# A change to a kernel

A Trainium2 kernel in raw Bass. Each change is traced through the code before it is run; then its result is given, and at the end why.

## The inputs

From the reference program:

~~~python
kernel_name = 'mk_conv_preact_d2_conv_nchw256_f65ef7'
~~~

The reference program's inputs, by name, type and shape:

~~~text
x: float32 [2, 256, 64, 64]
L0_conv_qkv_w: float32 [768, 256]
L0_conv_height_rel: float32 [127, 64]
L0_conv_width_rel: float32 [127, 64]
L1_conv_to_seq_w: float32 [256, 256]
L1_conv_to_seq_b: float32 [256]
L1_conv_in_proj_w: float32 [1024, 256]
L1_conv_conv_w: float32 [512, 4]
L1_conv_conv_b: float32 [512]
L1_conv_x_proj_w: float32 [48, 512]
L1_conv_dt_proj_w: float32 [512, 16]
L1_conv_dt_proj_b: float32 [512]
L1_conv_A_log: float32 [512, 16]
L1_conv_D: float32 [512]
L1_conv_out_proj_w: float32 [256, 512]
L1_conv_from_seq_w: float32 [256, 256]
L1_conv_from_seq_b: float32 [256]
~~~

## The kernel

This version passes the check below. Parts that the changes do not touch are left out, as marked.

~~~python
from contextlib import ExitStack
import concourse.bass as bass
from concourse import mybir
F32 = mybir.dt.float32
F32R = mybir.dt.float32r
ALU = mybir.AluOpType
ACT = mybir.ActivationFunctionType
AX = mybir.AxisListType
BATCH, C, HH, WW = 2, 256, 64, 64
L = HH * WW
P = 128
KT = C // P
EPS = 1e-5
HEADS, D = 4, 64
SCALE = float(D) ** -0.5
QB = 512
NB = L // QB
QT = QB // P
NKT = L // P
GK = 2
NG = NKT // GK
# ... lines 22 to 29 stand in the diff
NC = L // T
GN_STATS, GN_SCALE = KT * (L // 512) + KT, 5
GN_DVE = GN_STATS + GN_SCALE + KT
def stand_apart(e, passed):
    e.sem_inc(passed, 1)
def gn_stats(nc, e, base, xn, s, t):
    for k in range(KT):
        for j in range(L // 512):
            nc.vector.bn_stats(t["st"][:, k, j, :], xn[:, k, j * 512:(j + 1) * 512]).then_inc(s["gn_dve"], 1)
    e.wait_ge(s["gn_dve"], base + GN_STATS - KT)
    stand_apart(e, t["passed"])
    for k in range(KT):
        nc.vector.bn_aggr(t["mv"][:, k, :], t["st"][:, k, :, :].rearrange("p a b -> p (a b)")).then_inc(s["gn_dve"], 1)
def gn_scale(nc, role, e, base, n, s, t):
    done = base + GN_STATS
    if role == "vector":
        e.wait_ge(s["gn_pe"], 2 * n + 1)
        nc.vector.tensor_copy(t["mg"][:, :, :], t["gps"][:, 0:2 * KT].rearrange("p (k m) -> p k m", k=KT)).then_inc(s["gn_dve"], 1)
        e.wait_ge(s["gn_dve"], done + 1)
        nc.vector.tensor_tensor(t["df"][:, :], t["mv"][:, :, 0], t["mg"][:, :, 0], ALU.subtract).then_inc(s["gn_dve"], 1)
# ... lines 50 to 52 left out
        nc.vector.scalar_tensor_tensor(out=t["va"][:, :], in0=t["gps"][:, 0:KT], scalar=EPS, in1=t["mg"][:, :, 1],
# ... lines 54 to 57 left out
    elif role == "tensor":
        e.wait_ge(s["gn_dve"], done)
        nc.tensor.matmul(t["gps"][:, 0:2 * KT], t["gavg"][:, :], t["mv"][:, :, :].rearrange("p k m -> p (k m)"),
                         start=True, stop=True).then_inc(s["gn_pe"], 1)
        e.wait_ge(s["gn_dve"], done + 3)
        nc.tensor.matmul(t["gps"][:, 0:KT], t["gavg"][:, :], t["sq"][:, :], start=True, stop=True).then_inc(s["gn_pe"], 1)
# ... lines 64 to 66 left out
def gn_tiles(sb, layer):
    return {"st": sb(layer + "_gn_stats", [P, KT, L // 512, 6]), "mv": sb(layer + "_gn_meanvar", [P, KT, 2]),
            "mg": sb(layer + "_gn_group", [P, KT, 2]), "df": sb(layer + "_gn_diff", [P, KT]), "sq": sb(layer + "_gn_square", [P, KT]),
            "va": sb(layer + "_gn_var", [P, KT]), "sd": sb(layer + "_gn_sd", [P, KT]), "rs": sb(layer + "_gn_rstd", [P, KT])}
def attention_layer(nc, x, x1, w_qk, w_v, height_rel, width_rel, key_hot, pos_hot, identity, group_mean):
    with ExitStack() as ctx:
        def sb(name, shape, dt=F32):
            return ctx.enter_context(nc.sbuf_tensor(name, shape, dt))
        def sem(name):
            return ctx.enter_context(nc.semaphore(name))
        xn = sb("a_xn", [P, KT, L])
# ... lines 78 to 80 left out
        v_hl = sb("a_v_hl", [P, NKT, P], F32R)
        q_all = sb("a_q", [D, L])
        w_all = sb("a_w", [P, L], F32R)
        m_hi = sb("a_m_hi", [P, 2, QB], F32R)
        m_lo = sb("a_m_lo", [P, 2, QB], F32R)
        m_pos = sb("a_m_pos", [P, 2, 2, QB], F32R)
        q_blk = sb("a_q_blk", [D, QB])
        probs = sb("a_probs", [P, 2, GK, QB])
        p_hi = sb("a_p_hi", [P, 4, GK, QB], F32R)
# ... lines 90 to 96 stand in the diff
        gavg = sb("a_gavg", [P, P])
        col_max = sb("a_col_max", [P, QT, HH])
        row_sum = sb("a_row_sum", [P, QT, HH])
        q_max = sb("a_q_max", [P, QT])
        r_less = sb("a_r_less", [P, QT, 3 * D])
        rh = sb("a_rh", [P, QT, 66])
        ones = sb("a_ones", [P, D])
        weighed = sb("a_weighed", [D, QB])
        rec = sb("a_rec", [P, QT])
# ... lines 106 to 108 left out
        sc = ctx.enter_context(nc.psum_tensor("a_scores", [P, 2, GK, QB], F32))
        mx = ctx.enter_context(nc.psum_tensor("a_mx", [P, 2, 512], F32))
        oa = ctx.enter_context(nc.psum_tensor("a_oa", [P, QB], F32))
        mi = ctx.enter_context(nc.psum_tensor("a_mi", [P, 512], F32))
        t["gps"] = mi
        rh_ps = mx[:, 0, 0:QT * 66].rearrange("p (t r) -> p t r", t=QT)
        s = {n: sem("a_" + n) for n in ("gn_dve", "gn_pe", "gn_act")}
        const_in, x_in, wh_in = (sem("a_" + n) for n in ("const_in", "x_in", "wh_in"))
        res_in, x1_out = ([sem(f"a_{n}{k}") for k in range(2)] for n in ("res_in", "x1_out"))
        ones_set, hot_in = sem("a_ones_set"), sem("a_hot_in")
        passed = t["passed"] = sem("a_passed")
        proj_mm, prep_act, prep_dve, prep_pool = (sem("a_" + n) for n in ("proj_mm", "prep_act", "prep_dve", "prep_pool"))
# ... lines 121 to 123 left out
                                    "hi_act", "lo_dve"))
        score_mm, exp_act, lo_p, sum_pool, pv_mm, half_dve, oa_read, total_mm, rec_dve, spread_mm, norm_dve, out_pool = (
            sem("a_" + n) for n in ("score_mm", "exp_act", "lo_p", "sum_pool", "pv_mm", "half_dve", "oa_read", "total_mm",
                                    "rec_dve", "spread_mm", "norm_dve", "out_pool"))
        EXP0, LO0, SUM0 = 4, 2, 2
        def exp_count(B, g, which):
            return EXP0 + 2 * (B * NG + g) + which
        MAX_COUNT = (0, 2, 2, 3, 2, 3, 3, 3, 3, 3, 3, 3, 2, 0, 0, 0)
# ... lines 132 to 138 stand in the diff
            body(0, 0, 0, 2)
            body(0, 1, 1, 2)
            with e.Fori(1, NB // 2 - 1) as ii:
                body(ii, 0, 2, 2)
                body(ii, 1, 2, 2)
            body(NB // 2 - 1, 0, 2, 1)
            body(NB // 2 - 1, 1, 2, 0)
# ... lines 146 to 152 stand in the diff
                sp.wait_ge(proj_mm, b * (HEADS * PREP_UNITS))
                sp.dma_start(xn[:, :, :], x[bass.ds(b, 1), :, :].rearrange("o (k p) l -> (o p) k l", p=P)).then_inc(x_in, 16)
                with sp.Fori(0, HEADS) as h:
                    H = b * HEADS + h
                    sp.wait_ge(proj_mm, H * PREP_UNITS)
                    for k in range(KT):
# ... lines 159 to 164 stand in the diff
                                     .rearrange("o c l -> (o c) l")).then_inc(res_in[i % 2], 16)
            for k in range(2):
                sp.wait_ge(x1_out[k], 8 * BATCH * HEADS * NB)
        @block.gpsimd
        def _(pool):
            pool.dma_start(pos[:, :], pos_hot).then_inc(hot_in, 16)
            pool.dma_start(k_pos[D:P, :], key_hot).then_inc(hot_in, 16)
            nc.gpsimd.memset(ones[:, :], 1.0).then_inc(ones_set, 1)
            nc.gpsimd.memset(r_less[:, :, 0:D], 0.0).then_inc(ones_set, 1)
            pool.sem_inc(sum_pool, SUM0)
            def q_low(H, i, sl, sums_done):
                B = H * NB + i
                pool.wait_ge(sum_pool, SUM0 + sums_done)
                pool.wait_ge(first_act, 3 * B + 2)
                stand_apart(pool, passed)
                nc.gpsimd.tensor_tensor(m_lo[0:D, sl, :], q_all[:, bass.ds(i * QB, QB)], m_hi[0:D, sl, :], ALU.subtract).then_inc(blk_pool, 1)
                pool.wait_ge(blk_pool, B + 1)
            with pool.Fori(0, BATCH) as b:
                with pool.Fori(0, HEADS) as h:
                    H = b * HEADS + h
                    for c in range(NCH):
                        pool.wait_ge(prep_act, H * PREP_ACT + 2 * c + 1)
                        stand_apart(pool, passed)
                        nc.gpsimd.tensor_copy(k_pos[0:D, c * 512:(c + 1) * 512], k_hl[0:D, c * 512:(c + 1) * 512]).then_inc(prep_pool, 1)
                    q_low(H, 0, 0, H * NB * NG)
                    def finish(done, i, sl):
                        pool.wait_ge(norm_dve, done)
                        pool.wait_ge(res_in[sl], H * (8 * NB) + 8 * (i - sl) + 16)
                        stand_apart(pool, passed)
                        nc.gpsimd.tensor_tensor(x_res[:, sl, :], weighed[:, :], x_res[:, sl, :], ALU.add).then_inc(out_pool, 1)
                        pool.wait_ge(out_pool, done)
                        pool.dma_start(x1[bass.ds(b, 1), bass.ds(h * D, D), bass.ds(i * QB, QB)].rearrange("o c l -> (o c) l"),
                                       x_res[:, sl, :]).then_inc(x1_out[sl], 16)
                    def body(ii, sl, before, after):
                        i = 2 * ii + sl
                        B = H * NB + i
                        for g in range(1, NG):
                            pool.wait_ge(exp_act, exp_count(B, g, 1))
                            if g == 1:
                                if before:
                                    pool.wait_ge(total_mm, B - 1)
                                nc.gpsimd.tensor_tensor(p_sum[:, sl, :, :], probs[:, 0, :, :], probs[:, 1, :, :],
                                                        ALU.add).then_inc(sum_pool, 2)
                                if after:
                                    q_low(H, i + 1, 1 - sl, B * NG + 2)
                            else:
                                pool.wait_ge(sum_pool, SUM0 + B * NG + g)
                                nc.gpsimd.tensor_tensor(p_sum[:, sl, :, :], p_sum[:, sl, :, :], probs[:, g % 2, :, :],
                                                        ALU.add).then_inc(sum_pool, 1)
# ... lines 214 to 219 left out
        def _(act):
            act.sem_inc(exp_act, EXP0)
            def first_operands(H, i, sl):
                blk = bass.ds(i * QB, QB)
                act.wait_ge(rh_mm, H * NB + i)
                nc.scalar.activation(q_blk[:, :], q_all[:, blk], ACT.Copy).then_inc(first_act, 1)
                nc.scalar.activation(m_hi[0:D, sl, :], q_all[:, blk], ACT.Copy).then_inc(first_act, 1)
                nc.scalar.activation(m_hi[D:P, sl, :], w_all[D:P, blk], ACT.Copy).then_inc(first_act, 1)
            def other_operand(i, sl, n):
                blk = bass.ds(i * QB, QB)
                dst, src = ((m_lo[D:P, sl, :], q_all[:, blk]), (m_pos[0:D, sl, 0, :], w_all[0:D, blk]),
                            (m_pos[0:D, sl, 1, :], w_all[0:D, blk]))[n]
                nc.scalar.activation(dst, src, ACT.Copy).then_inc(blk_act, 1)
            with act.Fori(0, BATCH) as b:
                gn_scale(nc, "scalar", act, b * GN_DVE, b, s, t)
                with act.Fori(0, HEADS) as h:
                    H = b * HEADS + h
                    for u in range(NCH):
                        act.wait_ge(proj_mm, H * PREP_UNITS + u + 1)
                        cols = slice(u * 512, (u + 1) * 512)
                        nc.scalar.activation(k_hl[0:D, cols], unit_bank(u)[0:D, :], ACT.Copy, scale=SCALE).then_inc(prep_act, 1)
                        nc.scalar.activation(q_all[:, cols], unit_bank(u)[D:P, :], ACT.Copy).then_inc(prep_act, 1)
                    for u in range(8, 16):
                        act.wait_ge(proj_mm, H * PREP_UNITS + u + 1)
                        nc.scalar.activation(w_all[D:P, :].rearrange("p (y x) -> p x y", x=WW)[:, 8 * (u - 8):8 * (u - 7), :],
                                             unit_bank(u)[D:P, :].rearrange("p (x y) -> p x y", x=8), ACT.Copy).then_inc(prep_act, 1)
                    act.wait_ge(prep_act, H * PREP_ACT + 24)
                    first_operands(H, 0, 0)
# ... lines 248 to 266 stand in the diff
                        for g in range(NG):
                            act.wait_ge(score_mm, B * NG + g + 1)
                            act.wait_ge(lo_p, LO0 + B * NG + g - 1)
                            act.wait_ge(sum_pool, SUM0 + B * NG + g - 1)
                            nc.scalar.activation(probs[:, g % 2, :, :], sc[:, g % 2, :, :], ACT.Exp).then_inc(exp_act, 1)
                            nc.scalar.activation(p_hi[:, g % 4, :, :], sc[:, g % 2, :, :], ACT.Exp).then_inc(exp_act, 1)
                            if after and 1 <= g <= 3:
                                other_operand(i + 1, 1 - sl, g - 1)
                            if after and g == R_HI_AT:
                                r_hi(B + 1, 1 - sl)
                            if after == 2 and g == NG - 1:
# ... lines 278 to 280 left out
        def _(dve):
            dve.sem_inc(lo_p, LO0)
            with dve.Fori(0, BATCH) as b:
                dve.wait_ge(x_in, 16 * b + 16)
                gn_stats(nc, dve, b * GN_DVE, xn, s, t)
                gn_scale(nc, "vector", dve, b * GN_DVE, b, s, t)
                for k in range(KT):
                    nc.vector.tensor_scalar(xn[:, k, :], xn[:, k, :], t["mg"][:, k, 0:1], t["rs"][:, k:k + 1],
                                            ALU.subtract, ALU.mult).then_inc(s["gn_dve"], 1)
                with dve.Fori(0, HEADS) as h:
                    H = b * HEADS + h
                    for u in range(NCH):
                        dve.wait_ge(prep_act, H * PREP_ACT + 2 * u + 1)
                        cols = slice(u * 512, (u + 1) * 512)
                        nc.vector.scalar_tensor_tensor(out=k_hl[D:P, cols], in0=unit_bank(u)[0:D, :], scalar=SCALE,
                                                       in1=k_hl[0:D, cols], op0=ALU.mult, op1=ALU.subtract).then_inc(prep_dve, 1)
                    for u in range(8, 16):
                        dve.wait_ge(prep_act, H * PREP_ACT + 8 + u + 1)
                        hi, lo = (w_all[r, :].rearrange("p (y x) -> p x y", x=WW)[:, 8 * (u - 8):8 * (u - 7), :]
                                  for r in (slice(D, P), slice(0, D)))
                        nc.vector.tensor_tensor(lo, unit_bank(u)[D:P, :].rearrange("p (x y) -> p x y", x=8), hi,
                                                ALU.subtract).then_inc(prep_dve, 1)
# ... lines 303 to 305 left out
                    def column_max(B, ks):
                        for k in ks:
                            qt, c = divmod(k, NCH)
                            dve.wait_ge(mx_mm, B * (QT * NCH) + k + 1)
                            nc.vector.tensor_reduce(col_max[:, qt, c * 8:(c + 1) * 8],
                                                    mx[:, k % 2, :].rearrange("p (y x) -> p y x", x=WW), AX.X, ALU.max).then_inc(mx_red, 1)
                    def less_max(B):
                        dve.wait_ge(rh_dve, B + 1)
                        dve.wait_ge(mx_red, B * (QT * NCH) + QT * NCH)
                        for half in range(2):
                            r = slice(half * D, half * D + D)
                            nc.vector.tensor_tensor(row_sum[r, :, :], rh[r, :, 1 - half:1 - half + HH], col_max[r, :, :], ALU.add).then_inc(sum_dve, 1)
# ... lines 318 to 320 left out
                        for half in range(2):
                            r = slice(half * D, half * D + D)
                            for kh in range(2):
                                c0 = 1 - half + kh * 32
                                nc.vector.tensor_tensor(r_less[r, :, D + kh * D:2 * D + kh * D].rearrange("p t (a y) -> p t a y", a=2),
                                                        rh[r, :, c0:c0 + 32].unsqueeze(2).to_broadcast([D, QT, 2, 32]),
                                                        q_max[r, :].unsqueeze(2).unsqueeze(3).to_broadcast([D, QT, 2, 32]),
                                                        ALU.subtract).then_inc(rp_dve, 1)
                    def r_lo(B, sl):
                        dve.wait_ge(hi_act, B + 1)
                        nc.vector.tensor_tensor(m_pos[96:P, sl, :, :], mx[96:P, :, :], m_pos[96:P, sl, :, :], ALU.subtract).then_inc(lo_dve, 1)
                    def low_probs(B, g):
                        dve.wait_ge(exp_act, exp_count(B, g, 2))
                        nc.vector.tensor_tensor(p_lo[:, g % 4, :, :], probs[:, g % 2, :, :], p_hi[:, g % 4, :, :],
                                                ALU.subtract).then_inc(lo_p, 1)
                    def take_weighed(done):
                        dve.wait_ge(pv_mm, done * NG)
# ... lines 338 to 340 left out
                        nc.vector.tensor_tensor(weighed[:, :], oa[0:D, :], weighed[:, :], ALU.add).then_inc(oa_read, 1)
                    def invert_totals(done):
                        dve.wait_ge(total_mm, done)
                        nc.vector.reciprocal(rec[:, :], mi[:, 0:QT]).then_inc(rec_dve, 1)
                    def normalise(done):
                        dve.wait_ge(spread_mm, done)
                        dve.wait_ge(oa_read, done)
                        nc.vector.tensor_tensor(weighed[:, :], weighed[:, :], mi[0:D, :], ALU.mult).then_inc(norm_dve, 1)
# ... lines 349 to 365 stand in the diff
                        for g in range(NG):
                            if before and g == TAKE_AT:
                                take_weighed(B)
                            if after and g == HEIGHT_COPY_AT:
                                height_copy(B + 1)
                            if after:
                                column_max(B + 1, MAX_AT[g])
                            if after and g == R_LO_AT:
# ... lines 374 to 376 left out
                            elif before:
                                low_probs(B - 1, NG - 1)
# ... lines 379 to 384 left out
                        if not after:
                            low_probs(B, NG - 1)
# ... lines 387 to 390 left out
        @block.tensor
        def _(pe):
            pe.wait_ge(const_in, 16 * N_CONST)
            pe.wait_ge(hot_in, 32)
            pe.wait_ge(ones_set, 2)
            with pe.Fori(0, BATCH) as b:
                gn_scale(nc, "tensor", pe, b * GN_DVE, b, s, t)
                pe.wait_ge(s["gn_dve"], b * GN_DVE + GN_DVE)
# ... lines 399 to 411 stand in the diff
                            mm = nc.tensor.matmul(unit_bank(u), w_head[:, k, :, :].rearrange("p a d -> p (a d)"),
                                                  xn[:, k, u * 512:(u + 1) * 512], start=(k == 0), stop=(k == KT - 1))
                        mm.then_inc(proj_mm, 1)
                    pe.wait_ge(prep_act, H * PREP_ACT + 16)
                    for u in range(8, 16):
                        bank_free(u)
                        stand_apart(pe, passed)
                        for j in range(8):
                            xq = (u - 8) * 8 + j
# ... lines 421 to 433 stand in the diff
                        for qt in range(QT):
                            win = hrel[:, bass.ds(WW - 2 - 2 * qt - i * YQ, HH + 1)]
                            mm = nc.tensor.matmul(rh_ps[:, qt, 0:HH + 1], q_blk[:, qt * P:(qt + 1) * P], win, start=True, stop=True)
                        mm.then_inc(rh_mm, 1)
                    def max_scores(B, sl, k):
                        qt, c = divmod(k, NCH)
                        if k == 0:
                            pe.wait_ge(first_act, 3 * B + 3)
                            pe.wait_ge(rh_dve, B + 1)
                        elif k >= 2:
                            pe.wait_ge(mx_red, B * (QT * NCH) + k - 1)
                        nc.tensor.matmul(mx[:, k % 2, :], m_hi[:, sl, qt * P:(qt + 1) * P], k_pos[:, c * 512:(c + 1) * 512],
                                         start=True, stop=True).then_inc(mx_mm, 1)
                    def turn(B):
                        pe.wait_ge(rp_dve, 4 * B + 4)
                        for half in range(2):
                            for qt in range(QT):
                                mm = nc.tensor.transpose(mx[:, half, qt * P:(qt + 1) * P], r_less[:, qt, half * D:half * D + P], ident[:, :])
                        mm.then_inc(tr_mm, 1)
                    def scores(B, g, j, sl):
                        kt = g * GK + j
                        keys = slice(kt * P, (kt + 1) * P)
                        half, kp = divmod(kt, NKT // 2)
# ... lines 457 to 460 left out
                        mm = nc.tensor.matmul(sc[:, g % 2, j, :], pos[:, kp * P:(kp + 1) * P], m_pos[:, sl, half, :],
                                              start=False, stop=True)
                        if j == GK - 1:
                            mm.then_inc(score_mm, 1)
                    def weigh(B, g, part):
# ... lines 466 to 469 left out
                        else:
                            pe.wait_ge(lo_p, LO0 + B * NG + g + 1)
                        for j in range(GK):
                            kt = g * GK + j
                            mm = nc.tensor.matmul(oa[:, :], v_hl[:, kt, :], (p_hi, p_lo)[part][:, g % 4, j, :],
                                                  start=(kt == 0 and part == 0), stop=(kt == NKT - 1 and part == 1))
                        if part == 1:
                            mm.then_inc(pv_mm, 1)
                    def totals(done, sl):
                        pe.wait_ge(sum_pool, SUM0 + done * NG)
                        pe.wait_ge(norm_dve, done - 1)
                        for qt in range(QT):
                            for j in range(GK):
                                mm = nc.tensor.matmul(mi[:, qt:qt + 1], p_sum[:, sl, j, qt * P:(qt + 1) * P], ones[:, 0:1],
                                                      start=(j == 0), stop=(j == GK - 1))
                        mm.then_inc(total_mm, 1)
                    def spread(done):
                        pe.wait_ge(rec_dve, done)
                        for qt in range(QT):
                            mm = nc.tensor.matmul(mi[0:D, qt * P:(qt + 1) * P], rec[:, qt:qt + 1].to_broadcast([P, D]), ident[:, :],
                                                  start=True, stop=True)
# ... lines 491 to 509 stand in the diff
                        pe.wait_ge(lo_dve, B + 1)
                        pe.wait_ge(blk_act, B * BLK_ACT + BLK_ACT)
                        pe.wait_ge(blk_pool, B + 1)
                        stand_apart(pe, passed)
                        for g in range(NG):
                            ks = list(MAX_AT[g]) if after else []
                            def one_max():
                                if ks:
                                    max_scores(B + 1, 1 - sl, ks.pop(0))
                            if not before and g == 1:
                                pe.wait_ge(prep_dve, H * PREP_DVE + PREP_DVE)
                                stand_apart(pe, passed)
# ... lines 522 to 538 left out
                        if not after:
                            for g in (NG - 3, NG - 2, NG - 1):
# ... lines 541 to 545 left out
def mamba_layer(nc, x1, out, w_to, b_to, w_in, conv_w, conv_b, w_x, w_dt, b_dt, a_log, d_skip, w_out, w_from, b_from,
                identity, group_mean, pick):
    with ExitStack() as ctx:
        def sb(name, shape, dt=F32):
            return ctx.enter_context(nc.sbuf_tensor(name, shape, dt))
        def sem(name):
            return ctx.enter_context(nc.semaphore(name))
        x_in_t = sb("m_x_in", [P, KT, T])
        x_res = sb("m_x_res", [P, KT, T])
        seq = sb("m_seq", [P, KT, T])
# ... lines 556 to 566 left out
        RING = 4
        ring = sb("m_ring", [P, RING, DB, T])
        state = sb("m_state", [P, DB, NS])
        o_in = sb("m_o_in", [P, KT, T])
        s_to, s_in = sb("m_w_to", [P, KT, C]), sb("m_w_in", [P, KT, 2 * DI])
        s_x, s_dt = sb("m_w_x", [P, DB, 5 * NS]), sb("m_w_dt", [5 * NS, DI])
        s_out, s_from = sb("m_w_out", [P, DB, C]), sb("m_w_from", [P, KT, C])
        s_bto, s_bfrom = sb("m_b_to", [P, KT]), sb("m_b_from", [P, KT])
        s_cw, s_cb, s_bdt, s_d = sb("m_conv_w", [P, DB, DC]), sb("m_conv_b", [P, DB]), sb("m_b_dt", [P, DB]), sb("m_d", [P, DB])
        a_exp, a_neg = sb("m_a_exp", [P, DB, NS]), sb("m_a_neg", [P, DB, NS])
        ident, gavg = sb("m_ident", [P, P]), sb("m_gavg", [P, P])
        s_pick = sb("m_pick", [2 * 2 * NS, 2 * NS, P], F32R)
        tiles = [gn_tiles(sb, f"m{b}") for b in range(BATCH)]
        log_e, low_e = y, u_conv
        xn_all = ring[:, :, :, :].rearrange("p r k t -> p (r k t)").rearrange("p (k l) -> p k l", k=KT)
        yp = ctx.enter_context(nc.psum_tensor("m_yp", [P, DB, T], F32))
        wk = ctx.enter_context(nc.psum_tensor("m_wk", [P, 4, T], F32))
        s = {n: sem("m_" + n) for n in ("gn_dve", "gn_pe", "gn_act")}
        passed = sem("m_passed")
        GN_BASE = [b * (GN_STATS + GN_SCALE) for b in range(BATCH)]
        for t in tiles:
            t["gavg"], t["gps"], t["passed"] = gavg, yp[:, 0, :], passed
        const_in, hot_in, all_in, xc_in, res_in, out_out = (
            sem("m_" + n) for n in ("const_in", "hot_in", "all_in", "xc_in", "res_in", "out_out"))
        wk_mm, wk_act, wk_dve = sem("m_wk_mm"), sem("m_wk_act"), sem("m_wk_dve")
        x_norm, halo, conv, act_u, act_z, dt_act = (sem("m_" + n) for n in ("x_norm", "halo", "conv", "act_u", "act_z", "dt_act"))
        v_act, e_act, log_act, one_dve, low_pool, sum_dve, delta_dve, du_dve = (
            sem("m_" + n) for n in ("v_act", "e_act", "log_act", "one_dve", "low_pool", "sum_dve", "delta_dve", "du_dve"))
        a_act, a_dve, state0 = sem("m_a_act"), sem("m_a_dve"), sem("m_state0")
        da_act, dbu, scan, st_dve, hc_done, y_mm, yd_dve, y_pool = (
            sem("m_" + n) for n in ("da_act", "dbu", "scan", "st_dve", "hc_done", "y_mm", "yd_dve", "y_pool"))
        NCHUNK = BATCH * NC
        FRONT = {1: ["SEQ0", "SEQ1"], 3: ["U0"], 4: ["U1"], 5: ["U2", "U3"], 6: ["Z0", "Z1"], 7: ["Z2"], 8: ["Z3"], 9: ["XD"], 10: ["DT0", "DT1"], 11: ["DT2", "DT3"]}
        CONV_AT, SILU_AT, BC_AT, EXP_AT, LOG_AT = 4, 8, 9, 12, 13
        SUM_AT, DELTA_AT, DU_AT = 13, 14, 14
        POST = {2: ["OUT0"], 3: ["OUT1"], 4: ["FROM0", "FROM1"]}
        def order(front, post, states, first_bc):
            units = []
            for n in range(NS):
                if states and n + 1 < NS + (1 if front else 0):
                    units += [f"B{(n + 1) % NS}", f"C{(n + 1) % NS}"]
                units += (FRONT.get(n, []) if front else []) + (POST.get(n, []) if post else [])
            return units + (["B0", "C0"] if first_bc else [])
        ORDER = {"pro": order(True, False, False, True), "first": order(True, False, True, False),
# ... lines 611 to 614 left out
        def vector_holds(name):
            return name[:2] in ("SE", "FR", "XD")
        class BankCount:
            def __init__(self, kind, CH):
                self.kind, self.CH = kind, CH
            def before(self, counted):
# ... lines 621 to 624 left out
                if self.kind == "first":
                    return n("pro")
                if self.kind == "epi":
                    return n("pro") + n("first") + (NCHUNK - 2) * n("mid") + n("last")
                return n("pro") + n("first") + (self.CH - 1) * n("mid")
# ... lines 630 to 632 left out
            def mm(self, name):
# ... lines 634 to 644 left out
        def chunks(e, body):
            last = NC // 2 - 1
            for b in range(BATCH):
                for q in range(2):
                    body("first" if b == 0 and q == 0 else "mid", b, q, b * NC + q, q)
# ... lines 650 to 655 left out
        def chunk_of(tensor, b, c, off):
# ... lines 657 to 659 left out
            return tensor[b, :, bass.ds((c + off) * T, T)].rearrange("(k p) l -> p k l", p=P)
        block = ctx.enter_context(nc.Block())
        consts = [(s_to, w_to), (s_in, w_in), (s_x, w_x), (s_out, w_out), (s_from, w_from), (s_bto, b_to), (s_bfrom, b_from),
                  (s_cw, conv_w), (s_cb, conv_b), (s_bdt, b_dt), (s_d, d_skip), (a_exp, a_log), (ident, identity), (gavg, group_mean)]
        @block.sync
        def _(sp):
            sp.dma_start(xn_all, x1[0, :, :].rearrange("(k p) l -> p k l", p=P)).then_inc(all_in, 16)
            for dst, src in consts:
                sp.dma_start(dst[tuple(slice(None) for _ in dst.shape)], src).then_inc(const_in, 16)
            sp.dma_start(s_dt[4 * NS:5 * NS, :], w_dt).then_inc(const_in, 16)
            sp.dma_start(x_in_t[:, :, :], chunk_of(x1, 0, 0, 0)).then_inc(xc_in, 16)
            sp.dma_start(x_res[:, :, :], chunk_of(x1, 0, 0, 0)).then_inc(res_in, 16)
            for b in range(1, BATCH):
                sp.wait_ge(s["gn_dve"], GN_BASE[b - 1] + GN_STATS)
                sp.dma_start(xn_all, x1[b, :, :].rearrange("(k p) l -> p k l", p=P)).then_inc(all_in, 16)
            sp.wait_ge(wk_mm, BankCount("pro", 0).mm("SEQ1"))
            sp.dma_start(x_in_t[:, :, :], chunk_of(x1, 0, 0, 1)).then_inc(xc_in, 16)
            def body(kind, b, c, CH, q):
                at = BankCount(kind, CH)
                if kind != "last" and not (isinstance(CH, int) and CH + 2 >= NCHUNK):
                    sp.wait_ge(wk_mm, at.mm("SEQ1"))
                    sp.dma_start(x_in_t[:, :, :], chunk_of(x1, b, c, 2)).then_inc(xc_in, 16)
                if kind != "first":
                    sp.wait_ge(wk_dve, at.dve("FROM1"))
                    sp.dma_start(chunk_of(out, b, c, -1), x_res[:, :, :]).then_inc(out_out, 16)
                    sp.wait_ge(out_out, CH * 16)
                    sp.dma_start(x_res[:, :, :], chunk_of(x1, b, c, 0)).then_inc(res_in, 16)
            chunks(sp, body)
            sp.wait_ge(wk_dve, BankCount("epi", NCHUNK).dve("FROM1"))
            sp.dma_start(chunk_of(out, BATCH - 1, NC - 1, 0), x_res[:, :, :]).then_inc(out_out, 16)
            sp.wait_ge(out_out, 16 * NCHUNK)
        @block.gpsimd
        def _(pool):
            pool.dma_start(s_pick[:, :, :], pick).then_inc(hot_in, 16)
            def low_part(CH, q):
                pool.wait_ge(one_dve, CH + 1)
                nc.gpsimd.tensor_tensor(low_e[:, :, :], low_e[:, :, :], du[:, q, :, :], ALU.subtract).then_inc(low_pool, 1)
# ... lines 697 to 700 left out
            def body(kind, b, c, CH, q):
                at = BankCount(kind, CH)
                pool.wait_ge(du_dve, CH + 1)
                for n in range(NS):
                    if n == 0:
                        b_ready = BankCount("pro", 0).act("B0") if kind == "first" else at.before(scalar_holds) - 1
# ... lines 707 to 712 left out
                    if n == 1 and kind != "first":
# ... lines 714 to 719 left out
        def _(act):
# ... lines 721 to 723 left out
            def front(at, n, CH, q):
                for name in FRONT.get(n, []):
                    k = int(name[-1]) if name != "XD" else 0
                    if name[0] == "U":
                        if k == 0:
                            act.wait_ge(halo, CH + 1)
                        act.wait_ge(wk_mm, at.mm(name))
                        nc.scalar.activation(u_raw[:, k, DC - 1:], at.bank(name), ACT.Copy).then_inc(wk_act, 1)
                    if name[0] == "Z":
                        act.wait_ge(wk_mm, at.mm(name))
                        at_least(act, y_pool, CH - 1)
                        nc.scalar.activation(z_act[:, q, k, :], at.bank(name), ACT.Copy).then_inc(wk_act, 1)
                    if name == "XD":
                        act.wait_ge(wk_mm, at.mm(name))
                        nc.scalar.activation(dt_low[4 * NS:5 * NS, :], at.bank(name)[4 * NS:5 * NS, :], ACT.Copy).then_inc(dt_act, 1)
                        nc.scalar.activation(bc[:, q, :], at.bank(name)[0:4 * NS, :], ACT.Copy).then_inc(wk_act, 1)
                    if name[0] == "D":
                        act.wait_ge(wk_mm, at.mm(name))
# ... lines 742 to 745 left out
                if n == SILU_AT:
                    act.wait_ge(conv, (CH + 1) * (DB * DC))
                    nc.scalar.activation(u_act[:, q, :, :], u_conv[:, :, :], ACT.Silu).then_inc(act_u, 1)
                    act.wait_ge(wk_act, at.act("Z3"))
                    nc.scalar.activation(z_act[:, q, :, :], z_act[:, q, :, :], ACT.Silu).then_inc(act_z, 1)
                if n == EXP_AT:
                    act.wait_ge(wk_act, at.act("DT3"))
# ... lines 753 to 756 left out
            def copy_row(at, n, k, CH):
                name = f"{'BC'[k]}{n % NS}"
                act.wait_ge(wk_mm, at.mm(name))
                at_least(act, (dbu, hc_done)[k], CH * NS + n - 1)
                nc.scalar.activation(bc_all[:, n % 2, k, :], at.bank(name), ACT.Copy).then_inc(wk_act, 1)
# ... lines 762 to 768 left out
            def body(kind, b, c, CH, q):
# ... lines 770 to 772 left out
                for n in range(NS):
# ... lines 774 to 781 left out
                    if kind != "first":
                        post(at, n)
            def post(at, n):
                for name in POST.get(n, []):
                    if name[0] == "O":
                        act.wait_ge(wk_mm, at.mm(name))
                        nc.scalar.activation(o_in[:, int(name[-1]), :], at.bank(name), ACT.Copy).then_inc(wk_act, 1)
# ... lines 789 to 792 left out
        def _(dve):
# ... lines 794 to 800 left out
            def front(at, n, CH, q, b):
                if n == 0:
                    dve.wait_ge(xc_in, 16 * CH + 16)
                    for k in range(KT):
                        nc.vector.tensor_scalar(x_in_t[:, k, :], x_in_t[:, k, :], tiles[b]["mg"][:, k, 0:1], tiles[b]["rs"][:, k:k + 1],
                                                ALU.subtract, ALU.mult).then_inc(x_norm, 1)
                if n == 1:
                    for k in range(KT):
                        dve.wait_ge(wk_mm, at.mm(f"SEQ{k}"))
                        nc.vector.tensor_scalar(seq[:, k, :], at.bank(f"SEQ{k}"), s_bto[:, k:k + 1], None, ALU.add).then_inc(wk_dve, 1)
                if CONV_AT <= n < CONV_AT + DB:
                    k = n - CONV_AT
                    dve.wait_ge(wk_act, at.act(f"U{k}"))
                    for tap in range(DC):
                        src = u_raw[:, k, tap:tap + T]
                        if tap == 0:
                            nc.vector.tensor_scalar(u_conv[:, k, :], src, s_cw[:, k, 0:1], s_cb[:, k:k + 1],
                                                    ALU.mult, ALU.add).then_inc(conv, 1)
                        else:
                            dve.wait_ge(conv, CH * (DB * DC) + k * DC + tap)
                            nc.vector.scalar_tensor_tensor(out=u_conv[:, k, :], in0=src, scalar=s_cw[:, k, tap:tap + 1],
# ... lines 822 to 827 left out
                if n == BC_AT:
                    dve.wait_ge(wk_act, at.act("XD"))
                    nc.vector.tensor_tensor(bc[2 * NS:4 * NS, q, :], at.bank("XD")[2 * NS:4 * NS, :], bc[2 * NS:4 * NS, q, :],
                                            ALU.subtract).then_inc(wk_dve, 1)
# ... lines 832 to 835 left out
                if n == SUM_AT:
                    dve.wait_ge(log_act, CH + 1)
                    dve.wait_ge(low_pool, CH + 1)
                    nc.vector.tensor_tensor(log_e[:, :, :], log_e[:, :, :], low_e[:, :, :], ALU.subtract).then_inc(sum_dve, 1)
# ... lines 840 to 851 left out
            def residual(at, CH):
                dve.wait_ge(res_in, 16 * CH + 16)
                for k in range(KT):
                    dve.wait_ge(wk_mm, at.mm(f"FROM{k}"))
# ... lines 856 to 865 left out
            def body(kind, b, c, CH, q):
# ... lines 867 to 870 left out
                for n in range(NS):
# ... lines 872 to 882 left out
                    if n == 0 and kind != "first":
# ... lines 884 to 887 left out
                    if n == 0:
                        c_ready = BankCount("pro", 0).act("C0") if kind == "first" else at.before(scalar_holds)
                    else:
                        c_ready = at.act(f"C{n}")
# ... lines 892 to 894 left out
                    if n == max(POST) and kind != "first":
# ... lines 896 to 900 left out
        def _(pe):
# ... lines 902 to 904 left out
            def bank_free(at, name):
                units = ORDER[at.kind]
                i = units.index(name)
                if i < 4:
                    at_least(pe, wk_act, at.before(scalar_holds))
                    at_least(pe, wk_dve, at.before(vector_holds))
                elif vector_holds(units[i - 4]):
                    pe.wait_ge(wk_dve, at.dve(units[i - 4]))
                else:
                    pe.wait_ge(wk_act, at.act(units[i - 4]))
            def project(at, name, w, m, src, k_tiles):
                bank_free(at, name)
                for k in range(k_tiles):
                    mm = nc.tensor.matmul(at.bank(name), w[:, k, m * P:(m + 1) * P], src(k), start=(k == 0), stop=(k == k_tiles - 1))
                mm.then_inc(wk_mm, 1)
            def front(at, n, CH, q):
                for name in FRONT.get(n, []):
                    m = int(name[-1]) if name != "XD" else 0
                    if name == "SEQ0":
                        pe.wait_ge(x_norm, KT * CH + KT)
                    if name == "U0":
                        pe.wait_ge(wk_dve, at.dve("SEQ1"))
                    if name[0] == "S":
                        project(at, name, s_to, m, lambda k: x_in_t[:, k, :], KT)
                    if name[0] == "U":
                        project(at, name, s_in, m, lambda k: seq[:, k, :], KT)
                    if name[0] == "Z":
                        project(at, name, s_in, DB + m, lambda k: seq[:, k, :], KT)
                    if name == "XD":
                        pe.wait_ge(act_u, CH + 1)
                        bank_free(at, name)
                        for k in range(DB):
                            mm = nc.tensor.matmul(at.bank(name)[0:5 * NS, :], s_x[:, k, :], u_act[:, q, k, :], start=(k == 0), stop=(k == DB - 1))
                        mm.then_inc(wk_mm, 1)
                    if name[0] == "D":
                        if m == 0:
                            pe.wait_ge(dt_act, CH + 1)
                        bank_free(at, name)
                        nc.tensor.matmul(at.bank(name), s_dt[4 * NS:5 * NS, m * P:(m + 1) * P], dt_low[4 * NS:5 * NS, :],
                                         start=True, stop=True).then_inc(wk_mm, 1)
            def post(at, n, CH):
                for name in POST.get(n, []):
# ... lines 947 to 951 left out
                    else:
                        if m == 0:
                            pe.wait_ge(wk_act, at.act("OUT1"))
                        project(at, name, s_from, m, lambda k: o_in[:, k, :], KT)
            def copy_rows(at, n, q):
                for k in range(2):
                    name = f"{'BC'[k]}{n % NS}"
                    bank_free(at, name)
# ... lines 960 to 963 left out
            pe.wait_ge(wk_dve, pro.dve("XD"))
# ... lines 965 to 967 left out
            def body(kind, b, c, CH, q):
                at = BankCount(kind, CH)
                def add_up(n):
# ... lines 971 to 973 left out
                    for k in range(DB):
                        mm = nc.tensor.matmul(yp[:, k, :], ident[:, :], ring[:, n % RING, k, :], start=(n == 0), stop=(n == NS - 1))
                    mm.then_inc(y_mm, 1)
                for n in range(NS):
                    if n + 1 < NS:
                        copy_rows(at, n + 1, q)
                    elif kind != "last":
                        pe.wait_ge(wk_dve, at.dve("XD"))
# ... lines 982 to 984 left out
                    if kind != "first":
# ... lines 986 to 992 left out
ATT_IN = ["w_qk", "w_v", "height_rel", "width_rel", "key_hot", "pos_hot", "identity", "group_mean"]
MAM_IN = ["w_to", "b_to", "w_in", "conv_w", "conv_b", "w_x", "w_dt", "b_dt", "a_log", "d_skip", "w_out", "w_from", "b_from",
          "identity", "group_mean", "pick"]
def lay_out(inputs):
# ... lines 997 to 1009 left out
    return {
        "x": a["x"].reshape(BATCH, C, L),
        "w_qk": np.ascontiguousarray(w[:2 * C].reshape(2, HEADS, D, C).transpose(3, 1, 0, 2)),
        "w_v": np.ascontiguousarray(w[2 * C:].T.reshape(KT, P, C).transpose(1, 0, 2)),
# ... lines 1014 to 1047 left out
~~~

## The check

Each version is built for the chip and then run in the instruction-level simulator with its race detector on. The run must end, and the outputs must be finite and agree with the reference within bounds. A version can fail by a data race, a semaphore race, a deadlock, NaN or inf, wrong values, a read of memory that it has not written, or a refusal by the build. The simulator fills memory that was never written with NaN and refuses most reads of bytes that still belong to an earlier tile.

## Change 1, to the kernel above

~~~diff
--- before.py
+++ after.py
@@ -22,8 +22,8 @@
 NCH = L // 512
 REL = 2 * WW - 1
 YQ = QB // WW
-PREP_UNITS = 20
-PREP_ACT, PREP_DVE, BLK_ACT = 28, 20, 3
+PREP_UNITS = 28
+PREP_ACT, PREP_DVE, BLK_ACT = 36, 20, 3
 DI, NS, DC, DR = 512, 16, 4, 16
 DB = DI // P
 T = 512
@@ -90,7 +90,7 @@
         p_lo = sb("a_p_lo", [P, 4, GK, QB], F32R)
         p_sum = sb("a_p_sum", [P, 2, GK, QB])
         w_head = sb("a_w_head", [P, KT, 2, D])
-        w_val = sb("a_w_val", [P, KT, C])
+        w_val = sb("a_w_val", [P, KT, D])
         hrel = sb("a_hrel", [D, REL + 1])
         wrel = sb("a_wrel", [D, REL + 1])
         ident = sb("a_ident", [P, P])
@@ -132,7 +132,9 @@
         MAX_AT = [range(sum(MAX_COUNT[:g]), sum(MAX_COUNT[:g + 1])) for g in range(NG)]
         LAST_WEIGHED = ((NG - 3, NG - 2), (NG - 1,), ())
         HEIGHT_AT, HEIGHT_COPY_AT, LESS_AT, TURN_AT, R_HI_AT, R_LO_AT, TAKE_AT = 0, 1, 13, 14, 14, 15, 2
-        N_CONST = 5
+        N_CONST = 4
+        def v_stage(c):
+            return probs[c % 2 * D:c % 2 * D + D, c // 4, c // 2 % 2, :]
         def unit_bank(u):
             return sc[:, (u % 4) // 2, u % 2, :]
         def main_blocks(e, body):
@@ -146,7 +148,7 @@
         block = ctx.enter_context(nc.Block())
         @block.sync
         def _(sp):
-            for dst, src in ((w_val[:, :, :], w_v), (hrel[:, 0:REL], height_rel), (wrel[:, 0:REL], width_rel),
+            for dst, src in ((hrel[:, 0:REL], height_rel), (wrel[:, 0:REL], width_rel),
                              (ident[:, :], identity), (gavg[:, :], group_mean)):
                 sp.dma_start(dst, src).then_inc(const_in, 16)
             with sp.Fori(0, BATCH) as b:
@@ -159,6 +161,7 @@
                         for role in range(2):
                             sp.dma_start(w_head[:, k, 1 - role, :], w_qk[k * P:(k + 1) * P, bass.ds(h, 1), role, :]
                                          .rearrange("p o d -> p (o d)")).then_inc(wh_in, 16)
+                    sp.dma_start(w_val[:, :, :], w_v[:, :, bass.ds(h * D, D)]).then_inc(wh_in, 16)
                     for i in range(NB):
                         sp.wait_ge(x1_out[i % 2], H * (8 * NB) + 16 * (i // 2))
                         sp.dma_start(x_res[:, i % 2, :], x[bass.ds(b, 1), bass.ds(h * D, D), i * QB:(i + 1) * QB]
@@ -248,19 +251,24 @@
                     act.wait_ge(prep_dve, H * PREP_DVE + 16)
                     for n in range(3):
                         other_operand(0, 0, n)
+                    act.wait_ge(lo_p, LO0 + H * NB * NG)
+                    act.wait_ge(sum_pool, SUM0 + H * NB * NG)
+                    for u in range(16, 24):
+                        act.wait_ge(proj_mm, H * PREP_UNITS + u + 1)
+                        nc.scalar.activation(v_stage(u - 16), unit_bank(u)[0:D, :], ACT.Copy).then_inc(prep_act, 1)
                     def value_hi(u):
                         act.wait_ge(proj_mm, H * PREP_UNITS + u + 1)
-                        nc.scalar.activation(v_hl[:, 8 * (u - 16):8 * (u - 15), 0:D],
+                        nc.scalar.activation(v_hl[:, 8 * (u - 24):8 * (u - 23), 0:D],
                                              unit_bank(u).rearrange("p (t d) -> p t d", t=8), ACT.Copy).then_inc(prep_act, 1)
                     def r_hi(B, sl):
                         act.wait_ge(tr_mm, B + 1)
                         nc.scalar.activation(m_pos[D:P, sl, :, :], mx[D:P, :, :], ACT.Copy).then_inc(hi_act, 1)
-                    value_hi(16)
-                    value_hi(17)
+                    value_hi(24)
+                    value_hi(25)
                     first_operands(H, 1, 1)
-                    value_hi(18)
                     r_hi(H * NB, 0)
-                    value_hi(19)
+                    value_hi(26)
+                    value_hi(27)
                     def body(ii, sl, before, after):
                         i = 2 * ii + sl
                         B = H * NB + i
@@ -349,17 +357,16 @@
                     height_copy(H * NB)
                     def value_lo(u):
                         dve.wait_ge(prep_act, H * PREP_ACT + 8 + u + 1)
-                        v8 = v_hl[:, 8 * (u - 16):8 * (u - 15), :]
+                        v8 = v_hl[:, 8 * (u - 24):8 * (u - 23), :]
                         nc.vector.tensor_tensor(v8[:, :, D:P], unit_bank(u).rearrange("p (t d) -> p t d", t=8), v8[:, :, 0:D],
                                                 ALU.subtract).then_inc(prep_dve, 1)
-                    column_max(H * NB, range(16))
-                    value_lo(16)
-                    column_max(H * NB, range(16, 32))
+                    column_max(H * NB, range(QT * NCH))
                     less_max(H * NB)
-                    value_lo(17)
-                    value_lo(18)
+                    value_lo(24)
+                    value_lo(25)
                     r_lo(H * NB, 0)
-                    value_lo(19)
+                    value_lo(26)
+                    value_lo(27)
                     def body(ii, sl, before, after):
                         i = 2 * ii + sl
                         B = H * NB + i
@@ -399,13 +406,15 @@
                 stand_apart(pe, passed)
                 with pe.Fori(0, HEADS) as h:
                     H = b * HEADS + h
-                    pe.wait_ge(wh_in, H * 64 + 64)
+                    pe.wait_ge(wh_in, H * 80 + 80)
                     pe.wait_ge(exp_act, exp_count(H * NB, -1, 2))
                     def bank_free(u):
-                        if u >= 4:
-                            if u < 12:
-                                pe.wait_ge(prep_act, H * PREP_ACT + 2 * (u - 4) + 2)
+                        if 4 <= u < 12:
+                            pe.wait_ge(prep_act, H * PREP_ACT + 2 * (u - 4) + 2)
+                        if 4 <= u < 20:
                             pe.wait_ge(prep_dve, H * PREP_DVE + u - 4 + 1)
+                        if u >= 20:
+                            pe.wait_ge(prep_act, H * PREP_ACT + 8 + u - 4 + 1)
                     for u in range(NCH):
                         bank_free(u)
                         for k in range(KT):
@@ -421,13 +430,20 @@
                             mm = nc.tensor.matmul(unit_bank(u)[D:P, j * HH:(j + 1) * HH], wrel[:, WW - 1 - xq:2 * WW - 1 - xq],
                                                   q_all[:, :].rearrange("p (y x) -> p x y", x=WW)[:, xq, :], start=True, stop=True)
                         mm.then_inc(proj_mm, 1)
-                    def value_tile(u, j):
-                        tok = slice(((u - 16) * 8 + j) * P, ((u - 16) * 8 + j + 1) * P)
-                        for k in range(KT):
-                            mm = nc.tensor.matmul(unit_bank(u)[:, j * D:(j + 1) * D], xn[:, k, tok],
-                                                  w_val[:, k, bass.ds(h * D, D)], start=(k == 0), stop=(k == KT - 1))
-                        if j == 7:
+                    def value_product(u, k):
+                        cols = slice((u - 16) * 512, (u - 15) * 512)
+                        mm = nc.tensor.matmul(unit_bank(u)[0:D, :], w_val[:, k, :], xn[:, k, cols], start=(k == 0), stop=(k == KT - 1))
+                        if k == KT - 1:
                             mm.then_inc(proj_mm, 1)
+                    def turn_values(u):
+                        bank_free(u)
+                        pe.wait_ge(prep_act, H * PREP_ACT + 24 + 2 * (u - 24) + 2)
+                        stand_apart(pe, passed)
+                        for j in range(8):
+                            r = slice(j // 4 * D, j // 4 * D + D)
+                            mm = nc.tensor.transpose(unit_bank(u)[:, j * D:(j + 1) * D],
+                                                     v_stage(2 * (u - 24) + j // 4)[:, j % 4 * P:(j % 4 + 1) * P], ident[r, r])
+                        mm.then_inc(proj_mm, 1)
                     def height_logits(B, i):
                         pe.wait_ge(first_act, 3 * B + 1)
                         pe.wait_ge(lo_dve, B)
@@ -491,19 +507,17 @@
                         mm.then_inc(spread_mm, 1)
                     height_logits(H * NB, 0)
                     pe.wait_ge(prep_pool, H * NCH + NCH)
-                    for u in (16, 17):
+                    for u in range(16, 24):
                         bank_free(u)
-                        for j in range(8):
-                            for k in range(2):
-                                max_scores(H * NB, 0, 2 * (8 * (u - 16) + j) + k)
-                            value_tile(u, j)
-                    bank_free(18)
-                    for j in range(8):
-                        value_tile(18, j)
+                        for k in range(KT):
+                            for n in range(2):
+                                max_scores(H * NB, 0, 4 * (u - 16) + 2 * k + n)
+                            value_product(u, k)
+                    turn_values(24)
+                    turn_values(25)
                     turn(H * NB)
-                    bank_free(19)
-                    for j in range(8):
-                        value_tile(19, j)
+                    turn_values(26)
+                    turn_values(27)
                     def body(ii, sl, before, after):
                         i = 2 * ii + sl
                         B = H * NB + i
~~~

### Trace

1. The diff, in order.
 - Constants: `PREP_UNITS` goes 20 to 28, `PREP_ACT` 28 to 36.
 - `w_val` shrinks from [P,KT,C] to [P,KT,D]; `N_CONST` goes 5 to 4; `v_stage(c)` names half-partition slices of `probs`.
 - sync: `w_val` leaves the constants and is loaded per head, on `wh_in`.
 - scalar: waits on `lo_p` and `sum_pool`, eight copies (units 16..23) into `v_stage`, then `value_hi(24..27)`, reordered around `r_hi`.
 - vector: `value_lo(24..27)`, with `column_max` in one run.
 - tensor: `wh_in` target 80, a new `bank_free`, `value_product` (output `unit_bank(u)[0:D]`), `turn_values` (eight transposes into one `sc` bank) and a new issue order with `max_scores`.

2. Counts. Scalar increments of `prep_act` per head: units 0..7 give 16, units 8..15 bring 24, units 16..23 bring 32, `value_hi(24..27)` brings 36. That equals `PREP_ACT`. Vector: 8 + 8 + 4 = 20, equal to `PREP_DVE`. Tensor: units 0..27 give 28 `proj_mm`. `value_lo(24)` waits for 8+24+1 = 33, which is `value_hi(24)`; `value_lo(27)` waits for 36. The totals agree.

3. Loads. Constants are now `hrel`, `wrel`, `ident`, `gavg`: four, matching `16 * N_CONST`. Each head issues 2*2 `w_head` DMAs plus one for `w_val`, so 5*16 = 80, and `pe.wait_ge(wh_in, H * 80 + 80)` is the full sum. Could head 1's `w_val` overwrite head 0's while it is being read? `sp.wait_ge(proj_mm, H * PREP_UNITS)` at H=1 asks for 28, after all of head 0's products. The source `w_v[:, :, bass.ds(h * D, D)]` is [128,2,64], as is the destination.

4. Bank reuse, `unit_bank(u)` cycling over four banks.
 - u=8 frees unit 4: `prep_act` 10 and `prep_dve` 5.
 - u=16 frees unit 12: `prep_dve` 13. Vector read unit 12 after scalar's own copy, so both readers are covered.
 - u=20 frees unit 16: `prep_act` 8+16+1 = 25, the first staging copy.
 - u=24 frees unit 20: 29. u=27 frees unit 23: 32.
 
 At the far end, scores for g=0 use `sc[:, 0]`, units 24 and 25; the body waits `lo_dve` B+1, and `r_lo` follows `value_lo(25)` on the vector queue. Units 26 and 27 fall under `pe.wait_ge(prep_dve, H * PREP_DVE + PREP_DVE)` at g=1. The score calls' exact place is in left-out lines, but the bank split matches the old 16,17 / 18,19 split.

5. Staging in `probs`. Does anything still read the previous head's `probs` when scalar overwrites it? The readers are vector's `low_probs` and gpsimd's sums. NG = 16; gpsimd adds 2 at g=1 and 1 for g=2..15, so 16 per block. `act.wait_ge(lo_p, LO0 + H * NB * NG)` and the matching `sum_pool` wait cover both. In the other direction, the first `Exp` into `probs[:, 0]` must follow the transposes that read it: scalar's own `value_hi(27)` waits for `proj_mm` of unit 27, the last transposes. Every stage is written before use: `turn_values(24)` waits for 24+0+2 = 26, stages 0 and 1; unit 27 waits for 32, stages 6 and 7. Closed.

6. Token order. Stage c holds tokens 512c..512c+511. For u=24, j=0..3 take stage 0 and j=4..7 stage 1, giving key tiles 0..7, which `v_hl[:, 8 * (u - 24):...]` expects. Stages 0 and 1 lie on partitions 0:64 and 64:128 of `probs[:, 0, 0, :]`. For odd stages `ident[r, r]` is `ident[64:128, 64:128]`, itself an identity and on the same partitions as the data. Output [128,64], fp32 throughout; the values come out right if the writes land.

7. Deadlock. `max_scores` indices are 4*(u-16)+2k+n: 0..3 at u=16, 16..19 at u=20, 28..31 at u=23, and vector reduces 0..31 in that order. At u=20 tensor waits for scalar's copy of unit 16, which needs `prep_dve` 16 and older sums only. `turn` needs `rp_dve`, after `less_max`, which precedes `value_lo(24)` on vector. Scalar's `r_hi` needs `turn`, issued before units 26 and 27; `value_hi(26)` follows `r_hi`. `first_operands(H, 1, 1)` needs `rh_mm` H*NB+1, already given by `height_logits(H * NB, 0)`. No cycle.

8. The accumulation: `value_product` puts k=0 (start) and k=1 into `unit_bank(u)[0:D]` with two `max_scores` between them. Those go to `mx`, another bank, so no `start` clears the partial sum.

9. The transposes against each other. Within `turn_values(u)`:
 `r = slice(j // 4 * D, j // 4 * D + D)` and `mm = nc.tensor.transpose(unit_bank(u)[:, j * D:(j + 1) * D], v_stage(...)...`.
 At j=3 the operands sit on partitions 0:64, so the instruction occupies the lower row groups; at j=4 they sit on 64:128, the upper row groups. Both write all 128 partitions of one bank, columns 192:256 and 256:320. Does queue order suffice? The Trainium skill's page on TensorE says matmuls of different row groups run concurrently, with starts about 4 ns apart, though they start and end in program order. The PSUM page says different row tiles may not access one bank at the same time, that software must keep them apart, and that such writes into one bank × quadrant raise `PSUM_COLLISION`, even between two TensorE writes. Disjoint columns do not help, because the rule goes by bank and quadrant.
 
 What stands between j=3 and j=4? Only the Python loop. `stand_apart(pe, passed)` comes once, before j=0, and the sole increment on `proj_mm` hangs on j=7. No wait separates the pair. This occurs in every one of units 24..27 of each head.

10. Neighbours of the same kind. `turn` transposes full 128-row operands, and the width product uses `wrel` and `q_all` on partitions 0:64 only, so neither mixes row halves inside a bank. The pattern is new with this change. Between units, the bank changes and `bank_free` waits, so only the j=3 to j=4 step is exposed.

11. Weighing. Counts, bank reuse, staging and ordering close on printed lines. The remaining fault is that two row tiles write one PSUM bank back to back with nothing ordering them. It is met at unit 24 of the first head on every schedule, provided the race detector tracks row tiles; if it treats the tensor queue as fully ordered, the values are right and the version would pass. The forecast is a reported PSUM bank conflict, held with moderate confidence.

Verdict before the run: it fails with a data race (chance of passing: 42 in 100).

### Result

The version failed with a data race.

~~~text
PsumBankConflict: PSUM bank conflict (core 0): PE WRITE(a_scores) and the earlier PE WRITE(a_scores) both use PSUM bank 0, partitions 0-31, and nothing orders them: the earlier instruction is PE instruction #138 and engine PE is only synchronized with PE instructions through #130. PSUM collision: two Tensor Engine matmuls from different row tiles (stationary operands at SBUF partitions 0 and 64, tiling mode 64x128) write the same PSUM bank quadrant (partitions 0-127 and 0-127) without ordering. The PE array runs different row tiles of one tiling mode concurrently; on trn2 this is NRT error 1004 (PSUM_COLLISION) at 4 or more fp32 columns per matmul and silently wrong sums at 1-2 columns.
Prior Instruction I-4584 :  PE Matmult out=[dt.float32@a_scores_set+192:[[2048, 128], [1, 64]]] in=[dt.float32@a_ident_set:[[128, 64], [1, 64]], dt.float32@a_probs_set+384:[[2048, 64], [1, 128]]] start_tensor_calc=True stop_tensor_calc=True is_transpose=True tile_size=(64, 128) tile_position=(0, 0) 
Current Instruction I-4585 :  PE Matmult out=[dt.float32@a_scores_set+256:[[2048, 128], [1, 64]]] in=[dt.float32@a_ident_set+8256:[[128, 64], [1, 64]], dt.float32@a_probs_set+131072:[[2048, 64], [1, 128]]] start_tensor_calc=True stop_tensor_calc=True is_transpose=True tile_size=(64, 128) tile_position=(64, 0) 
~~~

## Trying a fix

Step 9 found this: I-4584 and I-4585 are j=3 and j=4 of unit 24, row tiles 0 and 64 in bank 0. A repair must give each bank one row tile. `v_stage` feeds all four units, so remapping it there, with `r`, mends every one.

~~~diff
--- before.py
+++ after.py
@@ -135,5 +135,5 @@
         N_CONST = 4
         def v_stage(c):
-            return probs[c % 2 * D:c % 2 * D + D, c // 4, c // 2 % 2, :]
+            return probs[c // 4 * D:c // 4 * D + D, c // 2 % 2, c % 2, :]
         def unit_bank(u):
             return sc[:, (u % 4) // 2, u % 2, :]
@@ -441,5 +441,5 @@
                         stand_apart(pe, passed)
                         for j in range(8):
-                            r = slice(j // 4 * D, j // 4 * D + D)
+                            r = slice((u - 24) // 2 * D, (u - 24) // 2 * D + D)
                             mm = nc.tensor.transpose(unit_bank(u)[:, j * D:(j + 1) * D],
                                                      v_stage(2 * (u - 24) + j // 4)[:, j % 4 * P:(j % 4 + 1) * P], ident[r, r])
~~~

Stages 0 to 3 now lie on partitions 0:64 and feed units 24 and 25; stages 4 to 7 lie on 64:128 and feed units 26 and 27. Each bank sees one row tile, and the halves meet only in different banks. The eight slots stay distinct, `ident[r, r]` stays on the data's partitions, and no count changes. What remains is a second fault hidden behind the first, perhaps in left-out lines; that seems unlikely. Chance of passing: 87 in 100.

The patched version passed the check.

The run confirms that the remapped staging cures the fault, on the simulator and not on a chip. It adds no wait and gives up nothing of the change. "A repair must give each bank one row tile" is too strong: a wait between j=3 and j=4 would order them too. "Each bank sees one row tile" holds only among the transposes: the width products of units 8 to 15 write these banks from 0:64, held apart by `bank_free`.

## Why change 1 failed

The Trainium skill's PSUM page decides the case: different row tiles may not access one bank at the same time, and software must keep them apart. Before the change, `value_tile` multiplied `xn[:, k, tok]`, all 128 partitions, so a value bank never met two row tiles within a unit.

The failing version would be expected to fail on a chip too: that page gives error 1004 from 4 fp32 columns per matmul, and each transpose writes 64. Not run on a chip.

The trace in hindsight. The forecast before the first run was right, and step 9 decided it. The recounted totals hold: `prep_act` 36, `prep_dve` 20, `proj_mm` 28, `wh_in` 80, and the waits 25, 29 and 32. Step 4's remark on the score calls and step 7's order of `turn` after `less_max` rest partly on left-out lines, so step 11's "close on printed lines" says too much. Step 7's "only" is also too strong: scalar's copy of unit 16 waits as well for `lo_p` and for unit 16's own `proj_mm`, which are both given earlier, so no cycle follows. The result settles step 11's doubt: the checker tracks row tiles and does not treat the tensor queue as full order. The failing run stopped at this pair; the patched version ran to the end with values within bounds, which bears out the counts, the token order and the absence of a deadlock.

To carry over. When a change splits transposes or matmuls over groups of partitions, check whether instructions from different row tiles of one tiling mode, such as those with stationary operands at partitions 0 and 64, write the same 32-partition quadrant of one PSUM bank with nothing but queue order between them; queue order and disjoint columns do not separate row tiles of one tiling mode.
